# A change to a kernel

A Trainium2 kernel in raw Bass. Each change is traced through the code before it is run; then its result is given, and at the end why.

## The inputs

From the reference program:

~~~python
kernel_name = 'mk_flamingo_gated_d2_seqx_r8_5d1c3a'
~~~

The reference program's inputs, by name, type and shape:

~~~text
x: float32 [64, 64, 256]
ctx_2048: float32 [64, 64, 256]
g_xattn: float32 [2]
g_ffn: float32 [2]
L0_xattn_Wq: float32 [256, 256]
L0_xattn_bq: float32 [256]
L0_xattn_Wk: float32 [256, 256]
L0_xattn_bk: float32 [256]
L0_xattn_Wv: float32 [256, 256]
L0_xattn_bv: float32 [256]
L0_xattn_Wo: float32 [256, 256]
L0_xattn_bo: float32 [256]
L0_ffn_gate_w: float32 [16, 256]
L0_ffn_gate_b: float32 [16]
L0_ffn_w1: float32 [16, 176, 256]
L0_ffn_b1: float32 [16, 176]
L0_ffn_w2: float32 [16, 256, 176]
L0_ffn_b2: float32 [16, 256]
L0_ffn_w3: float32 [16, 176, 256]
L0_ffn_b3: float32 [16, 176]
L0_ffn_ws1: float32 [352, 256]
L0_ffn_bs1: float32 [352]
L0_ffn_ws2: float32 [256, 352]
L0_ffn_bs2: float32 [256]
L0_ffn_ws3: float32 [352, 256]
L0_ffn_bs3: float32 [352]
L1_xattn_w: float32 [256]
L1_xattn_u: float32 [256]
L1_ffn_gate_weight: float32 [64, 256]
L1_ffn_gate_up_weights: float32 [64, 256, 192]
L1_ffn_down_weights: float32 [64, 96, 256]
~~~

## The kernel

This version passes the check below. Parts that the changes do not touch are left out, as marked.

~~~python
from contextlib import ExitStack
import concourse.bass as bass
from concourse import mybir
F32 = mybir.dt.float32
BF16 = mybir.dt.bfloat16
I32 = mybir.dt.int32
U32 = mybir.dt.uint32
ALU = mybir.AluOpType
ACT = mybir.ActivationFunctionType
AX = mybir.AxisListType.X
P = 128
D = 256
KC = D // P
NTOK = 64 * 64
NT = NTOK // P
GT = 4
GS = GT * P
NG = NTOK // GS
HEADS = 16
HD = D // HEADS
TB = P // HD
NN = GS // TB
BR = P // HEADS
BC = NN // BR
SEQ = 64
GB = GS // SEQ
# ... lines 27 to 31 left out
TD = 16
YB = 8
HB = 4
NB = TD // HB
# ... lines 36 to 39 left out
RS = NB
SUM_ROOM = 8
# ... lines 42 to 48 stand in the diff
        self.MH = hidden // chunks
        self.tiles = -(-(NTOK * top // P + experts - 1) // TD) * TD
# ... lines 51 to 56 left out
def flamingo(nc, x, ctxT, gates, wqkvT, bqkv, woT, bo, gate0T, gate0b, exp0, exp0b, sh1T, sh3T, sh2T, shb, bs2,
             wkv_w, wkv_u, gate1T, exp1, out):
    qkv_d = nc.dram_tensor("qkv_d", (NG, 3, D, GS), F32).ap()
    o_d = nc.dram_tensor("o_d", (NG, D, GS), F32).ap()
    x_d = nc.dram_tensor("x_d", (P, NT * D), F32).ap()
    xs_d = {L.name: nc.dram_tensor(f"xs_{L.name}", (L.tiles * P, RW), F32).ap() for L in (L0, L1)}
    void_d = nc.dram_tensor("void_d", (VE * P, RW), F32).ap()
    y_d = {L.name: nc.dram_tensor(f"y_{L.name}", (NTOK * CHOICES + VE * P, D), F32).ap() for L in (L0, L1)}
    ctx = ExitStack()
    with ctx:
# ... lines 67 to 72 left out
        def sem(name):
            return ctx.enter_context(nc.semaphore(name))
# ... lines 75 to 80 stand in the diff
        before = sb("before", [P, P], BF16)
        tgate = sb("tgate", [P, 4])
        stats = sb("stats", [P, NT, 6])
        mean = sb("mean", [P, NT])
        rstd = sb("rstd", [P, NT])
        mean_v = sb("mean_v", [P, NT])
# ... lines 87 to 96 left out
        ps = ctx.enter_context(nc.psum_tensor("ps", [P, 8, 512], F32))
        with ExitStack() as st:
            s_ = sb_in(st)
            k_diag = [s_(f"k_diag{s}", [P, TB, HEADS, NN]) for s in range(2)]
            k_end = nc.sbuf_base
# ... lines 102 to 115 stand in the diff
            n_x = s_("n_x", [P, 2, GT, D])
            a_w = s_("a_w", [P, 3 * KC, D])
# ... lines 118 to 125 stand in the diff
                ge=s_("r_ge", [P, GT, E]), s=s_("r_s", [P, GT, E]), m=s_("r_m", [P, GT, E], BF16),
                t1=s_("r_t1", [P, GT]), t2=s_("r_t2", [P, GT]), val=s_("r_val", [P, GT, CHOICES]),
# ... lines 128 to 135 left out
        with ExitStack() as st:
            s_ = sb_in(st)
            s_("h_x", [P, NB, HB, RW])
# ... lines 139 to 143 left out
            d_o = s_("d_o", [P, 2, KC, GS])
# ... lines 145 to 151 left out
            e_sg = s_("e_sg", [P, 2, GS])
            e_h = s_("e_h", [P, 3, GS])
            g0_end = nc.sbuf_base
            assert g0_end <= k_end
        with ExitStack() as st:
            s_ = sb_in(st)
            s_("h_x", [P, NB, HB, RW])
            r_l["b"] = routing(s_, L1.E)
            e_g1 = s_("e_g1", [P, KC, L1.E])
            g1_end = nc.sbuf_base
        with ExitStack() as st:
            s_ = sb_in(st)
            h_x = s_("h_x", [P, NB, HB, RW])
            h_ix = s_("h_ix", [P, NB * HB], I32)
            h_oh = s_("h_oh", [P, HB, CH1])
            h_mw = s_("h_mw", [P, HB, 2, CH1])
            h_sum = s_("h_sum", [P, NB, HB, 2])
# ... lines 169 to 172 left out
            with ExitStack() as st1:
# ... lines 174 to 176 left out
                if nc.sbuf_base < g1_end:
                    s1("gap1", [P, (g1_end - nc.sbuf_base) // 4])
                w1_base = nc.sbuf_base
                w_all1 = s1("w_all1", [P, L1.E * L1.W])
                in_front = (nc.sbuf_top - big - w1_base) // (L1.W * 4)
# ... lines 182 to 184 left out
            if nc.sbuf_base < g0_end:
                s_("gap", [P, (g0_end - nc.sbuf_base) // 4])
            w_all0 = s_("w_all0", [P, L0.E * L0.W])
            assert nc.sbuf_base <= nc.sbuf_top - big, (nc.sbuf_base, nc.sbuf_top - big)
        with ExitStack() as st:
            s_ = sb_in(st)
            s_("h_x", [P, NB, HB, RW])
            s_("routing", [P, (g1_end - nc.sbuf_base) // 4])
# ... lines 193 to 196 left out
            w_v = s_("w_v", [P, 2, KC, GS])
# ... lines 198 to 210 left out
            w_end = nc.sbuf_base
            k_a = s_("k_a", [P, GT, L0.K * D])
            assert nc.sbuf_base <= nc.sbuf_top - big, (nc.sbuf_base, nc.sbuf_top - big)
        with ExitStack() as st:
            s_ = sb_in(st)
            s_("h_x", [P, NB, HB, RW])
            c_a = s_("c_a", [P, GT, CHOICES * D])
            c_x = s_("c_x", [P, GT, D])
            assert nc.sbuf_base <= nc.sbuf_top - big
        free_first = -(-(w_end - w1_base) // (L1.W * 4))
        weight_parts = [(free_first, in_front), (0, free_first), (in_front, L1.E)]
        stage_done = sem("stage_done")
        spacer = sem("spacer")
        in_sem = sem("in_sem")
        in_count = [0]
        x_in = [sem(f"x_in{q}") for q in range(4)]
        const_ready = sem("const_ready")
        tanh_done = sem("tanh_done")
        var_ready = sem("var_ready")
        std_ready = sem("std_ready")
        xn_ready = sem("xn_ready")
# ... lines 232 to 240 stand in the diff
        sc_done = sem("sc_done")
        sub_done = sem("sub_done")
# ... lines 243 to 248 left out
        ot_ready = sem("ot_ready")
        o_st = [sem(f"o_st{s}") for s in range(2)]
        o_in = [sem(f"o_in{s}") for s in range(2)]
        op_done = sem("op_done")
# ... lines 253 to 259 stand in the diff
        front_free = sem("front_free")
        g_var = sem("g_var")
# ... lines 262 to 278 left out
        lay = {}
        for L in (L0, L1):
# ... lines 281 to 287 stand in the diff
                u_done=sem(f"u_done{n}"),
                b_done=sem(f"b_done{n}"),
# ... lines 290 to 315 left out
        wk_in = sem("wk_in")
        wk_var = sem("wk_var")
        wk_std = sem("wk_std")
        wk_xn = sem("wk_xn")
        wk_tr = sem("wk_tr")
# ... lines 321 to 327 stand in the diff
        void_in = sem("void_in")
        void1_st = sem("void1_st")
        block = ctx.enter_context(nc.Block())
        stages = ["A", "B", "G0", "H0", "M", "H1", "I1"]
# ... lines 332 to 355 left out
                room[j] = room.get(j, 0) + 1
        halves = [h_x[:, NB - 1].rearrange("p j c -> p (j c)")[:, 0:CHOICES // 2 * D], s_b[:]]
# ... lines 358 to 367 stand in the diff
                sp.dma_start(dst, src).then_inc(in_sem, 16)
# ... lines 369 to 389 stand in the diff
                for t in range(TB):
                    rows = slice(HD * t, HD * t + HD)
                    sp.dma_start(k_diag[s][rows, t], qk_v[bass.ds(g, 1), 0, t].rearrange("a d h n -> (a d) h n"))\
                      .then_inc(kq_in[s], 16)
# ... lines 394 to 400 stand in the diff
                q_load(g, s)
            def v_load(g):
                for t in range(TB):
# ... lines 404 to 416 stand in the diff
            kq_load(2, 0)
            sp.wait_ge(pv_done, 1)
# ... lines 419 to 421 left out
            with sp.Fori(1, NG // 2 - 1) as b:
# ... lines 423 to 430 left out
            def attended(g):
                sp.wait_ge(o_st[g % 2], 16 * (g // 2 + 2))
# ... lines 433 to 444 left out
            sp.dma_start(e_b[:], shb).then_inc(shared_in, 16)
            sp.dma_start(e_bs2[:], bs2.partition_broadcast(P)).then_inc(shared_in, 16)
            default_rows = xs_d["b"].rearrange("(n p r) c -> n p (r c)", p=P, r=VT)
            default_tiles = void_d[0:VT * P].rearrange("(p r) c -> p (r c)", p=P)
            end_stage(sp, "B")
            for g in range(2, NG):
                sp.wait_ge(op_done, g - 1)
                attended(g)
                e = 4 * (g - 2)
                if e < L0.E:
# ... lines 455 to 458 left out
            end_stage(sp, "G0")
# ... lines 460 to 486 left out
            def slots(L):
                q = lay[L.name]
                nb = NB_OF[L.name]
                rows = xs_d[L.name].rearrange("(n p) c -> p n c", p=P)
# ... lines 491 to 495 left out
                for m in range(max(n, max(load_at, default=0) + 1)):
                    if m < n:
# ... lines 498 to 500 left out
                        sp.dma_start(h_x[:, m % nb], rows[:, m * HB:(m + 1) * HB, :]).then_inc(q["x_in"][m % nb], 16)
                    if L is L0 and nb <= m < nb + L1.tiles // VT:
# ... lines 503 to 506 left out
            sp.wait_ge(void1_st, 16 * (L1.tiles // VT))
            end_stage(sp, "H0")
            y_of = of_tokens(L0)
            def context_in(g):
                if g >= 2:
                    sp.wait_ge(wk_vu, g - 1)
                sp.dma_start(w_v[:, g % 2], ctx_v[g]).then_inc(wk_v[g % 2], 16)
            def residual_out(g):
                sp.wait_ge(wk_yu, g + 1)
                cols = slice(g * GT * D, (g + 1) * GT * D)
# ... lines 517 to 523 stand in the diff
            for g in range(NG):
                if g:
# ... lines 526 to 536 left out
            end_stage(sp, "M")
            slots(L1)
            end_stage(sp, "H1")
# ... lines 540 to 549 left out
            end_stage(sp, "I1")
        n_load = {"A": 3, "H0": 4}
        w_count = {"a": L0.E // 4, "b": L0.E // 4 + sum(-(-(e1 - e0) // WB) for e0, e1 in weight_parts)}
        @block.gpsimd
        def _(pool):
            pool.memset(ones[:], 1.0)
            pool.memset(ones_h[:], 1.0)
            voids = k_diag[0][:].rearrange("p t h n -> p (t h n)")[:, 0:VE * RW].rearrange("p (n c) -> p n c", c=RW)
# ... lines 558 to 560 left out
            pool.affine_select(out=ident[:], in_=ones[:], pattern=[[-1, P]], compare_op=ALU.is_equal, fill=0.0,
# ... lines 562 to 570 left out
            count(voids[:, :, RW - 1], [[P, VE]], base=NTOK * CHOICES, step=1)
            for L in (L0, L1):
                for k in range(4):
                    pool.memset(place[L.name][:, k:k + 1], float(1 << L.bits * k))
# ... lines 575 to 584 stand in the diff
            def voids_in(first, last):
                for i in range(first, last):
                    pool.dma_start(default_rows[i], default_tiles).then_inc(void0_st, 16)
                    pool.wait_ge(void0_st, 16 * i + 16)
            n_void = L0.tiles // VT
            voids_in(0, n_void // 3)
            end_stage(pool, "A")
# ... lines 592 to 602 left out
            def dispatch(L):
                q = lay[L.name]
                for g in range(NG):
                    pool.wait_ge(g_slot, done[L.name] + g + 1)
                    for j in range(GT):
                        for k in range(L.K):
                            pool.indirect_dma_start(
                                xs_d[L.name], bass.IndirectOffsetOnAxis(ap=slot_of[:, g * GT + j, k:k + 1], axis=0),
                                h_x[:, g % NB, j, :], None).then_inc(q["row_st"][g % NB], 16)
            def dispatched(L):
                for s in range(NB):
                    pool.wait_ge(lay[L.name]["row_st"][s], 16 * GT * L.K * (NG // NB))
            def experts(L):
                q = lay[L.name]
                def body(b):
                    for s in range(TD):
                        i = TD * b + s
                        pool.wait_ge(q["y_done"], i + YB + 1)
                        pool.sem_inc(spacer, 1)
                        pool.indirect_dma_start(
                            y_d[L.name], bass.IndirectOffsetOnAxis(ap=h_ix[:, s:s + 1], axis=0),
# ... lines 624 to 630 left out
            end_stage(pool, "B")
            dispatch(L0)
            dispatched(L0)
            end_stage(pool, "G0")
            experts(L0)
            end_stage(pool, "H0")
# ... lines 637 to 646 left out
            end_stage(pool, "M")
            experts(L1)
            end_stage(pool, "H1")
# ... lines 650 to 685 stand in the diff
                        m = pe.matmul(ps[32 * (e // 2):32 * (e // 2) + 32, bank + c // 4, (c % 4) * P:(c % 4 + 1) * P],
                                      stationary(BR * c + e, HEADS * (1 - e % 2)), moving(BR * c + e),
                                      start=(e % 2 == 0), stop=(e % 2 == 1))
                return m
            def scores_of(g, s, b, used=True):
# ... lines 691 to 697 stand in the diff
                pe.wait_ge(o_done, g + 1)
                pe.wait_ge(ot_ready, g + 1)
                for c in range(BC):
                    m = pe.transpose(ps[:, 6 + c // 4, (c % 4) * P:(c % 4 + 1) * P],
                                     o_nm[:, c * P:(c + 1) * P], ident[:])
                m.then_inc(ot_done, 1)
            def results_of(g, back):
# ... lines 705 to 708 left out
                block_products(4, lambda n, z0: pT_pad[:, n, z0:z0 + 2 * HEADS],
                               lambda n: v_diag[:, :, :, n].rearrange("p t d -> p (t d)"))\
                    .then_inc(pv_done, 1)
            def exponentials_back(g, s):
                pe.wait_ge(exp_done, g + 1)
                for c in range(BC):
                    m = pe.transpose(ps[:, 2 + c // 4, (c % 4) * P:(c % 4 + 1) * P],
# ... lines 716 to 722 stand in the diff
            exponentials_back(1, 1)
            with pe.Fori(1, NG // 2) as b:
# ... lines 725 to 740 left out
            def turned(L, g):
                pe.wait_ge(g_norm, done[L.name] + g + 1)
                for j in range(GT):
                    for c in range(KC):
                        m = pe.transpose(ps[:, turn_bank[L.name] + c, j * P:(j + 1) * P], h_x[:, g % NB, j, c * P:(c + 1) * P],
                                         ident[:])
# ... lines 747 to 765 left out
            def experts_of_tiles(L, nth):
                pe.wait_ge(tiles_done, nth)
# ... lines 768 to 821 left out
            def experts(L, w_all):
                q = lay[L.name]
                h1 = L.H // L.NC
                def tr(i, s, b):
                    nb = NB_OF[L.name]
                    if s % HB == 0:
                        pe.wait_ge(q["x_in"][i // HB % nb], 16 * (i // HB // nb) + 16)
# ... lines 829 to 832 left out
                def up(i, s, e):
                    pe.wait_ge(q["t_ready"], i + 3)
                    for c in range(KC):
                        m = pe.matmul(ps[:, 2 + s % 2, 0:2 * L.H], h_xT[:, s % 2, c, :],
                                      w_all[:, bass.ds(e * L.W + c * 2 * L.H, 2 * L.H)],
                                      start=(c == 0), stop=(c == KC - 1))
                    m.then_inc(q["u_done"], 1)
                def turn(i, s):
                    pe.wait_ge(q["h_done"], i + 3)
                    for j in range(L.NC):
                        m = pe.transpose(ps[0:h1, 4 + s % 2, j * P:(j + 1) * P],
                                         h_h[:, s % 2, j * h1:(j + 1) * h1], ident[:])
                    m.then_inc(q["ht_done"], 1)
                def down(i, s, e):
                    pe.wait_ge(q["ht_ready"], i + 3)
                    pe.wait_ge(q["y_done"], i + YB - 1)
                    for j in range(L.NC):
                        w = h1 + (1 if L.bias and j == 0 else 0)
                        m = pe.matmul(ps[:, 6 + s % 2, 0:D], h_hT[0:w, s % 2, j, :],
                                      w_all[0:w, bass.ds(e * L.W + L.up0 + j * D, D)],
# ... lines 853 to 882 left out
            end_stage(pe, "H0")
            def last_choices_summed():
                pe.wait_ge(k_in, 16)
                for h in range(2):
                    for k in range(L0.K):
                        m = pe.matmul(ps[:, h, :], ident[:], k_a[:, 2 * h:2 * h + 2, k * D:(k + 1) * D],
                                      start=(k == 0), stop=(k == L0.K - 1))
                m.then_inc(k_done, 1)
            def differences(g, c):
# ... lines 892 to 894 left out
                for v, (a, b) in enumerate(((o_prev, o_now), (key, o_now), (o_prev, largest), (key, largest))):
# ... lines 896 to 898 left out
                    pe.matmul(ps[:, spread[n % 3], :], ident[:], a, start=True, stop=False)
                    pe.matmul(ps[:, spread[n % 3], :], minus[:], b, start=False, stop=True).then_inc(wk_less, 1)
            def keys_turned(g):
                pe.wait_ge(wk_xn, g + 1)
                for j in range(GT):
                    for c in range(KC):
                        m = pe.transpose(ps[:, 4 + c, j * P:(j + 1) * P], w_n1[:, j, c * P:(c + 1) * P], ident[:])
                m.then_inc(wk_tr, 1)
            def states_back(g):
# ... lines 908 to 910 left out
                for j in range(GT):
                    for c in range(KC):
                        m = pe.transpose(ps[:, j // 2, (j % 2) * D + c * P:(j % 2) * D + c * P + P],
# ... lines 914 to 920 stand in the diff
                if g < NG:
                    differences(g, 0)
                    differences(g, 1)
                if g:
                    turned(L1, g - 1)
                    logits(L1, g - 1, e_g1)
# ... lines 927 to 933 left out
            end_stage(pe, "M")
            experts(L1, w_all1)
            end_stage(pe, "H1")
# ... lines 937 to 975 stand in the diff
                act.wait_ge(sub_done, g + 1)
                act.activation(probs[:, s], probs[:, s], ACT.Exp).then_inc(exp_done, 1)
            def exponentials_out(g):
                act.wait_ge(pt_done, g + 1)
                act.copy(pT_pad[:, :, HEADS:2 * HEADS],
                         ps[:, 2:4, :].rearrange("p a (n h) -> p (a n) h", h=HEADS)).then_inc(pt_ready, 1)
            def results_out(g, s, b):
                act.wait_ge(ot_done, g + 1)
                act.wait_ge(o_st[s], 16 * b + 16)
                act.copy(oT[:, s].rearrange("p h n -> p n h"),
                         ps[:, 6:8, :].rearrange("p a (n h) -> p (a n) h", h=HEADS)).then_inc(ot_ready, 1)
                act.wait_ge(ot_ready, g + 2)
                act.dma_start(ost_v[bass.ds(g, 1)].rearrange("a p h n -> (a p) h n"), oT[:, s])\
                   .then_inc(o_st[s], 16)
# ... lines 990 to 992 left out
            with act.Fori(1, NG // 2) as b:
# ... lines 994 to 997 left out
            def deviations(L, g):
                act.wait_ge(g_var, done[L.name] + g + 1)
                part = slice(g * GT, g * GT + GT)
                act.activation(rstd[:, part], mean_v[:, part], ACT.Sqrt).then_inc(g_std, 1)
            def turned(L, g):
                act.wait_ge(g_tr, done[L.name] + g + 1)
                for c in range(KC):
                    m = act.copy(e_xT[:, g % 2, c, :], ps[:, turn_bank[L.name] + c, :])
# ... lines 1006 to 1010 left out
            def shared_gate(g, q):
# ... lines 1012 to 1015 left out
                act.activation(e_sg[0:w, n % 2, :], ps[0:w, 4 + 2 * (n % 2), :], ACT.Silu, bias=e_b[0:w, q:q + 1])\
# ... lines 1017 to 1022 left out
            end_stage(act, "B")
# ... lines 1024 to 1036 left out
            end_stage(act, "G0")
            def experts(L):
                q = lay[L.name]
                h1 = L.H // L.NC
                def tr(i, s):
                    act.wait_ge(q["t_done"], i + 3)
                    act.wait_ge(q["u_done"], i + 1)
                    act.copy(h_xT[:, s % 2].rearrange("p c n -> p (c n)"), ps[:, s % 2, 0:D])\
                       .then_inc(q["t_ready"], 1)
                def gate(i, s):
                    if L.bias:
# ... lines 1048 to 1051 left out
                    src = h_gu[:, s % 2, 0:L.H] if L.bias else ps[:, 2 + s % 2, 0:L.H]
                    act.activation(h_sg[:, s % 2, 0:L.H], src, ACT.Silu).then_inc(q["s_done"], 1)
                def turn(i, s):
                    act.wait_ge(q["ht_done"], i + 3)
                    act.wait_ge(q["d_done"], i + 1)
                    act.copy(h_hT[0:h1, s % 2, 0:L.NC, :].rearrange("p j n -> p (j n)"),
# ... lines 1058 to 1086 left out
            end_stage(act, "H0")
            def key_deviations(n, part):
                act.wait_ge(wk_var, n)
                act.activation(rstd[:, part], mean_v[:, part], ACT.Sqrt).then_inc(wk_std, 1)
            def scaled(g, dst):
                for j in range(GT):
                    t = g * GT + j
                    m = act.activation(dst[:, j, 0:D], x_res[:, t, :], ACT.Identity, bias=mean[:, t:t + 1],
                                       scale=rstd[:, t:t + 1])
# ... lines 1096 to 1101 left out
            def rows_normalised(g):
                act.wait_ge(g_scale, g + 1)
                scaled(g, h_x[:, g % NB]).then_inc(g_norm, 1)
            def keys_turned(g):
                act.wait_ge(wk_tr, g + 1)
                for c in range(KC):
                    m = act.copy(w_k[:, c, :, 1:SEQ + 1], ps[:, 4 + c, :].rearrange("p (b t) -> p b t", t=SEQ))
                m.then_inc(wk_k, 1)
            def decays(g, c):
                outs = (w_a2[:, c, :, 1:SEQ + 1], w_e2[:, c, :, 1:SEQ + 1], w_ex[:, c, 0], w_ex[:, c, 1])
                shifts = (w_wu[:, c:c + 1], None, None, w_wu[:, KC + c:KC + c + 1])
                for v in range(4):
                    n = 4 * (2 * g + c) + v
                    src = ps[:, spread[n % 3], :].rearrange("p (b t) -> p b t", t=SEQ)
                    act.wait_ge(wk_less, n + 1)
                    if shifts[v] is None:
                        act.activation(outs[v], src, ACT.Exp).then_inc(wk_exp, 1)
                    else:
                        act.activation(outs[v], src, ACT.Exp, bias=shifts[v]).then_inc(wk_exp, 1)
            key_deviations(1, slice(0, NT - GT))
# ... lines 1122 to 1128 stand in the diff
                    decays(g, 1)
                if g:
# ... lines 1131 to 1134 left out
                if g == 1:
                    key_deviations(2, slice(NT - GT, NT))
# ... lines 1137 to 1139 left out
            end_stage(act, "M")
            experts(L1)
            end_stage(act, "H1")
            end_stage(act, "I1")
        @block.vector
        def _(dve):
            dve.sem_inc(sh_h, 2)
            for L in (L0, L1):
                dve.sem_inc(lay[L.name]["h_done"], 2)
                dve.sem_inc(lay[L.name]["y_done"], YB)
            def group_stats(g):
                for j in range(GT):
                    t = g * GT + j
                    dve.bn_stats(stats[:, bass.ds(t, 1), :].rearrange("p a k -> p (a k)"),
                                 x_res[:, bass.ds(t, 1), :].rearrange("p a d -> p (a d)"))
            def moments(nth, have_stats=False):
                if not have_stats:
                    with dve.Fori(0, NG) as g:
# ... lines 1158 to 1161 left out
                dve.tensor_tensor(mean_v[:], stats[:, :, 2], stats[:, :, 5], ALU.add)
                dve.drain()
                dve.tensor_scalar(mean[:], mean[:], 0.5, None, ALU.mult)
                dve.tensor_scalar(mean_v[:], mean_v[:], 1.0 / D, EPS, ALU.mult, ALU.add)
                dve.tensor_tensor(tmp_t[:], tmp_t[:], tmp_t[:], ALU.mult)
                dve.drain()
                dve.scalar_tensor_tensor(mean_v[:], tmp_t[:], 0.25, mean_v[:], ALU.mult, ALU.add)\
                   .then_inc(var_ready, 1)
                dve.wait_ge(std_ready, nth)
                dve.reciprocal(rstd[:], rstd[:])
                dve.drain()
            def normed(dst, t):
# ... lines 1174 to 1197 stand in the diff
            def less_maxima(g, s, used):
                dve.wait_ge(sc_done, g + 1)
# ... lines 1200 to 1203 left out
                dve.tensor_tensor(probs[:, s].rearrange("p (n g) -> p n g", g=HEADS), by_key,
                                  smax[:].unsqueeze(2).to_broadcast([P, BC * TB, HEADS]), ALU.subtract)\
                   .then_inc(sub_done, 1)
            def their_sums(g, s):
                dve.wait_ge(exp_done, g + 1)
                dve.reduce_sum(rsum[:, s], probs[:, s].rearrange("p (n g) -> p n g", g=HEADS), AX)
# ... lines 1210 to 1226 left out
            with dve.Fori(1, NG // 2) as b:
# ... lines 1228 to 1231 left out
            def tiles_of(g, ap):
                return ap[:, bass.ds(g * GT, GT), :]
            def group_of(g, ap):
                return tiles_of(g, ap).rearrange("p t d -> p (t d)")
            def moments_of(g, ready=None):
                for t in range(g * GT, g * GT + GT):
                    dve.bn_stats(stats[:, t, :], x_res[:, t, :])
                moments_from_stats(slice(g * GT, g * GT + GT), ready)
            def moments_from_stats(part, ready):
                dve.drain()
                dve.tensor_tensor(tmp_t[:, part], stats[:, part, 1], stats[:, part, 4], ALU.subtract)
                dve.tensor_tensor(mean_v[:, part], stats[:, part, 2], stats[:, part, 5], ALU.add)
# ... lines 1244 to 1246 left out
                dve.tensor_scalar(mean_v[:, part], mean_v[:, part], 1.0 / D, EPS, ALU.mult, ALU.add)
                dve.tensor_scalar(mean[:, part], mean[:, part], 0.5, None, ALU.mult)
                dve.drain()
                dve.scalar_tensor_tensor(mean_v[:, part], tmp_t[:, part], 0.25, mean_v[:, part], ALU.mult, ALU.add)\
                   .then_inc(ready or g_var, 1)
            def normalised_rows(L, g):
                q = lay[L.name]
                part = slice(g * GT, g * GT + GT)
                if g >= NB:
                    dve.wait_ge(q["row_st"][g % NB], 16 * GT * L.K * (g // NB))
                dve.tensor_copy(h_x[:, g % NB, :, RW - CH1 - 1:RW], tail[:, part, :])
                dve.wait_ge(g_std, done[L.name] + g + 1)
                dve.reciprocal(rstd[:, part], rstd[:, part])
                dve.drain()
                for j in range(GT):
                    t = g * GT + j
                    m = dve.tensor_scalar(h_x[:, g % NB, j, 0:D], x_res[:, t, :], mean[:, t:t + 1], rstd[:, t:t + 1],
# ... lines 1264 to 1345 left out
                dve.tensor_scalar(r["on"][:], r["new"][:], 0.0, None, ALU.is_gt)
# ... lines 1347 to 1356 left out
                dve.tensor_tensor(r["on"][:], r["on"][:], r["d"][:], ALU.mult)
# ... lines 1358 to 1370 left out
            def tiles_of_experts(L, nth):
# ... lines 1372 to 1379 left out
                dve.wait_ge(tiles_sum, nth)
# ... lines 1381 to 1463 left out
            def experts(L):
                q = lay[L.name]
                nb = NB_OF[L.name]
                def compare(i):
                    slot = i // HB % nb
                    dve.wait_ge(q["x_in"][slot], 16 * (i // HB // nb) + 16)
# ... lines 1470 to 1483 left out
                def hidden(i, s, e):
                    if L.bias:
                        dve.wait_ge(q["u_done"], i + 3)
                        dve.tensor_tensor(h_gu[:, s % 2, :], ps[:, 2 + s % 2, 0:2 * L.H],
                                          w_bias[:, bass.ds(e * 2 * L.H, 2 * L.H)], ALU.add).then_inc(q["b_done"], 1)
# ... lines 1489 to 1491 left out
                    src = h_gu[:, s % 2, L.H:2 * L.H] if L.bias else ps[:, 2 + s % 2, L.H:2 * L.H]
# ... lines 1493 to 1496 left out
                def result(i, s, used):
                    if used is not None:
                        dve.wait_ge(q["y_st"][s % YB], 16 * used)
                        dve.sem_inc(spacer, 1)
# ... lines 1501 to 1588 left out
            moments_from_stats(slice(0, NT - GT), wk_var)
            end_stage(dve, "H0")
# ... lines 1591 to 1597 left out
            def scale_of(part):
                dve.reciprocal(rstd[:, part], rstd[:, part])
                dve.drain()
                return dve.scalar_tensor_tensor(mean[:, part], mean[:, part], -1.0, rstd[:, part], ALU.mult, ALU.mult)
# ... lines 1602 to 1604 left out
            def row_scales(g):
                part = slice(g * GT, g * GT + GT)
                if g >= NB:
                    dve.wait_ge(lay["b"]["row_st"][g % NB], 16 * GT * L1.K * (g // NB))
                dve.tensor_copy(h_x[:, g % NB, :, RW - CH1 - 1:RW], tail[:, part, :])
# ... lines 1610 to 1652 left out
            def residual(g):
                dve.wait_ge(wk_yt, g + 1)
                dve.scalar_tensor_tensor(group_of(g, x_res), ps[:, 0:2, :].rearrange("p a n -> p (a n)"),
                                         tgate[:, 1:2], group_of(g, x_res), ALU.mult, ALU.add).then_inc(wk_yu, 1)
                dve.drain()
# ... lines 1658 to 1664 stand in the diff
            dve.drain()
# ... lines 1666 to 1669 left out
            for g in range(NG + 1):
# ... lines 1671 to 1686 left out
                if g == 2:
                    key_scales(2, slice(NT - GT, NT))
# ... lines 1689 to 1699 left out
            end_stage(dve, "M")
            experts(L1)
            end_stage(dve, "H1")
# ... lines 1703 to 1712 left out
            end_stage(dve, "I1")
def kernel(**inputs):
# ... lines 1715 to 1737 left out
    feeds = dict(
        x=a["x"].reshape(NTOK, D),
        ctxT=np.ascontiguousarray(a["ctx_2048"].reshape(NTOK, D).T),
# ... lines 1741 to 1747 left out
        gate1T=a["L1_ffn_gate_weight"].T, exp1=exp1,
# ... lines 1749 to 1759 left out
~~~

## The check

Each version is built for the chip and then run in the instruction-level simulator with its race detector on. The run must end, and the outputs must be finite and agree with the reference within bounds. A version can fail by a data race, a semaphore race, a deadlock, NaN or inf, wrong values, a read of memory that it has not written, or a refusal by the build. The simulator fills memory that was never written with NaN and refuses most reads of bytes that still belong to an earlier tile.

## Change 1, to the kernel above

~~~diff
--- before.py
+++ after.py
@@ -42,7 +42,7 @@
 NB_OF = {"a": NB, "b": NB - 1}
 ROUND = 12582912.0
 VT = YB
-VE = 16
+VE = VT
 class Layer:
     def __init__(self, name, experts, top, hidden, chunks, bias):
         self.name, self.E, self.K, self.H, self.NC, self.bias = name, experts, top, hidden, chunks, bias
@@ -75,6 +75,8 @@
         sb = sb_in(ctx)
         big = NT * D * 4
         x_res = nc.alloc_sbuf_tensor_at("x_res", [P, NT, D], F32, offset=nc.sbuf_top - big)
+        q_room = 3 * HEADS * NN * 4
+        q_first = nc.alloc_sbuf_tensor_at("q_pad0", [P, 3 * HEADS, NN], F32, offset=nc.sbuf_top - big - q_room)
         ident = sb("ident", [P, P])
         ones = sb("ones", [P, P])
         ones_h = sb("ones_h", [P, P], BF16)
@@ -102,14 +104,14 @@
             v_diag = s_("v_diag", [P, TB, HD, NN])
             bo_row = s_("bo_row", [P, D])
             a_base = nc.sbuf_base
-            q_pad = s_("q_pad", [P, 2, 3 * HEADS, NN])
+            q_pad = [q_first, s_("q_pad1", [P, 3 * HEADS, NN])]
             probs = s_("probs", [P, 2, BC * P])
             pT_pad = s_("pT_pad", [P, NN, 3 * HEADS])
             o_nm = s_("o_nm", [P, BC * P])
             oT = s_("oT", [P, 2, HEADS, NN])
             smax = s_("smax", [P, BC * TB])
             rsum = s_("rsum", [P, 2, BC * TB])
-            assert nc.sbuf_base <= nc.sbuf_top - big
+            assert nc.sbuf_base <= nc.sbuf_top - big - q_room
         with ExitStack() as st:
             s_ = sb_in(st)
             s_("diagonals", [P, (a_base - nc.sbuf_base) // 4])
@@ -118,8 +120,9 @@
             a_b = s_("a_b", [P, 3 * KC])
             a_ctx = s_("a_ctx", [P, 2, KC, GS])
             a_xT = s_("a_xT", [P, 2, KC, GS])
-            a_out = s_("a_out", [P, 2, 3 * KC, GS])
-            assert nc.sbuf_base <= nc.sbuf_top - big
+            a_kv = s_("a_kv", [P, 2, 2 * KC, GS])
+            a_q = s_("a_q", [P, KC, GS])
+            assert nc.sbuf_base <= nc.sbuf_top - big - q_room, (nc.sbuf_base, nc.sbuf_top - big - q_room)
         def routing(s_, E):
             r = dict(
                 p=s_("r_p", [P, GT, E]), by=s_("r_by", [P, GT, E]), hot=s_("r_hot", [P, GT, E]),
@@ -232,9 +235,12 @@
         tr_done = sem("tr_done")
         xT_ready = sem("xT_ready")
         ctx_in = [sem(f"ctx_in{s}") for s in range(2)]
-        proj_done = sem("proj_done")
-        proj_out = sem("proj_out")
-        qkv_st = [sem(f"qkv_st{s}") for s in range(2)]
+        kv_done = sem("kv_done")
+        kv_out = sem("kv_out")
+        kv_st = [sem(f"kv_st{s}") for s in range(2)]
+        q_done = sem("q_done")
+        q_out = sem("q_out")
+        q_st = sem("q_st")
         pad_zero = sem("pad_zero")
         kq_in = [sem(f"kq_in{s}") for s in range(2)]
         v_in = sem("v_in")
@@ -253,7 +259,6 @@
         d_in = sem("d_in")
         bo_in = sem("bo_in")
         gate_in = sem("gate_in")
-        gate1_in = sem("gate1_in")
         shared_in = sem("shared_in")
         void0_st = sem("void0_st")
         diag_zero = sem("diag_zero")
@@ -281,7 +286,7 @@
             n = L.name
             lay[n] = dict(
                 row_st=[sem(f"row_st{n}{s}") for s in range(RS)],
-                x_in=[sem(f"x_in{n}{s}") for s in range(NB)],
+                x_in=[sem(f"x_in{n}{s}") for s in range(NB_OF[n])],
                 ix_ready=sem(f"ix_ready{n}"),
                 t_done=sem(f"t_done{n}"),
                 t_ready=sem(f"t_ready{n}"),
@@ -321,7 +326,6 @@
         wk_k = sem("wk_k")
         k_in = sem("k_in")
         k_done = sem("k_done")
-        k_used = sem("k_used")
         w_in = sem("w_in")
         x_st = sem("x_st")
         out_st = sem("out_st")
@@ -358,10 +362,11 @@
         def four_experts(eng, L, q):
             word = eng.value_load(tile_w[0:1, bass.ds(q, 1)], min_val=0, max_val=(1 << 4 * L.bits) - 1)
             return [(word >> L.bits * k) & (L.E - 1) for k in range(4)]
+        def wait_stage(eng, name):
+            eng.wait_ge(stage_done, 5 * (stages.index(name) + 1))
         def end_stage(eng, name):
-            n = stages.index(name) + 1
             eng.drain().then_inc(stage_done, 1)
-            eng.wait_ge(stage_done, 5 * n)
+            wait_stage(eng, name)
         @block.sync
         def _(sp):
             def load(dst, src):
@@ -369,21 +374,25 @@
                 in_count[0] += 1
             def loaded():
                 sp.wait_ge(in_sem, 16 * in_count[0])
+            ctx_v = ctxT.rearrange("(c p) (g n) -> g p c n", p=P, n=GS)
             x_v = x.rearrange("(t p) d -> p t d", p=P)
-            for q in range(4):
+            def a_context(g):
+                if g >= 2:
+                    sp.wait_ge(kv_done, 2 * KC * (g - 1))
+                sp.dma_start(a_ctx[:, g % 2], ctx_v[g]).then_inc(ctx_in[g % 2], 16)
+            def x_load(q):
                 part = slice(q * NT // 4, (q + 1) * NT // 4)
                 sp.dma_start(x_res[:, part, :], x_v[:, part, :]).then_inc(x_in[q], 16)
             load(a_w[:], wqkvT.rearrange("(a p) n -> p a n", p=P))
+            a_context(0)
             load(a_b[:], bqkv)
+            x_load(0)
             load(tgate[:], gates.partition_broadcast(P))
-            ctx_v = ctxT.rearrange("(c p) (g n) -> g p c n", p=P, n=GS)
-            def a_group(b, s):
-                sp.wait_ge(proj_done, 12 * b + 6 * s + 6)
-                sp.dma_start(a_ctx[:, s], ctx_v[bass.ds(2 * b + s, 1)].rearrange("a p c n -> (a p) c n"))\
-                  .then_inc(ctx_in[s], 16)
-            with sp.Fori(0, NG // 2) as b:
-                for s in range(2):
-                    a_group(b, s)
+            a_context(1)
+            for q in range(1, 4):
+                x_load(q)
+            for g in range(2, NG):
+                a_context(g)
             qk_v = qkv_d.rearrange("u j (h d) (t n) -> u j t d h n", h=HEADS, t=TB)
             v_v = qkv_d.rearrange("u j (g d) (t n) -> u j t g d n", g=HEADS, t=TB)
             def k_load(g, s):
@@ -394,7 +403,7 @@
             def q_load(g, s):
                 for t in range(TB):
                     rows = slice(HD * t, HD * t + HD)
-                    sp.dma_start(q_pad[rows, s, HEADS:2 * HEADS],
+                    sp.dma_start(q_pad[s][rows, HEADS:2 * HEADS],
                                  qk_v[bass.ds(g, 1), 2, t].rearrange("a d h n -> (a d) h n")).then_inc(kq_in[s], 16)
             def kq_load(g, s):
                 k_load(g, s)
@@ -404,13 +413,14 @@
                     sp.dma_start(v_diag[HEADS * t:HEADS * t + HEADS, t],
                                  v_v[bass.ds(g, 1), 1, t].rearrange("a g d n -> (a g) d n")).then_inc(v_in, 16)
             sp.wait_ge(diag_zero, 1)
-            sp.wait_ge(qkv_st[0], 16 * 2)
+            sp.wait_ge(kv_st[0], 16 * 3)
             k_load(0, 0)
             v_load(0)
-            sp.wait_ge(qkv_st[1], 16 * 2)
+            sp.wait_ge(q_st, 16 * 2)
+            q_load(0, 0)
+            sp.wait_ge(kv_st[1], 16 * 3)
             k_load(1, 1)
             end_stage(sp, "A")
-            q_load(0, 0)
             q_load(1, 1)
             sp.dma_start(bo_row[:], bo.partition_broadcast(P)).then_inc(bo_in, 16)
             sp.wait_ge(sc_done, 1)
@@ -517,7 +527,7 @@
                 sp.dma_start(x_d[:, cols], x_res[:].rearrange("p t d -> p (t d)")[:, cols]).then_inc(x_st, 16)
             sp.dma_start(w_wu[:, 0:KC], wkv_w).then_inc(wk_in, 16)
             sp.dma_start(w_wu[:, KC:2 * KC], wkv_u).then_inc(wk_in, 16)
-            sp.dma_start(e_g1[:], gate1T.rearrange("(c p) n -> p c n", p=P)).then_inc(gate1_in, 16)
+            sp.dma_start(e_g1[:], gate1T.rearrange("(c p) n -> p c n", p=P)).then_inc(wk_in, 16)
             context_in(0)
             context_in(1)
             sp.dma_start(k_a[:], y_of[NG - 1, :, :, 0:L0.K * D]).then_inc(k_in, 16)
@@ -575,10 +585,10 @@
             count(tail[:, :, 1:CH1], [[P * CHOICES, NT], [1, CHOICES]], step=CHOICES)
             pool.drain().then_inc(const_ready, 4)
             pool.dma_start(void_d.rearrange("(n p) c -> p n c", p=P), voids).then_inc(void_in, 16)
+            pool.memset(k_diag[1][:], 0.0)
+            pool.memset(v_diag[:], 0.0)
             pool.wait_ge(void_in, 16)
-            for s in range(2):
-                pool.memset(k_diag[s][:], 0.0)
-            pool.memset(v_diag[:], 0.0)
+            pool.memset(k_diag[0][:], 0.0)
             pool.drain().then_inc(diag_zero, 1)
             default_rows = xs_d["a"].rearrange("(n p r) c -> n p (r c)", p=P, r=VT)
             default_tiles = void_d[0:VT * P].rearrange("(p r) c -> p (r c)", p=P)
@@ -650,36 +660,46 @@
             end_stage(pool, "I1")
         @block.tensor
         def _(pe):
-            pe.sem_inc(tr_done, 2)
-            pe.sem_inc(proj_done, 12)
             for L in (L0, L1):
                 for name in ("t_done", "u_done", "ht_done", "d_done"):
                     pe.sem_inc(lay[L.name][name], 2)
-            def transposes(n, s):
-                pe.wait_ge(xn_ready, n + 1)
-                pe.wait_ge(xT_ready, n + 1)
+            def transposes(g):
+                pe.wait_ge(xn_ready, g + 1)
+                if g:
+                    pe.wait_ge(xT_ready, g)
                 for j in range(GT):
                     for c in range(KC):
-                        m = pe.transpose(ps[:, c, j * P:(j + 1) * P], n_x[:, s, j, c * P:(c + 1) * P], ident[:])
+                        m = pe.transpose(ps[:, c, j * P:(j + 1) * P], n_x[:, g % 2, j, c * P:(c + 1) * P], ident[:])
                 m.then_inc(tr_done, 1)
+            def projection(j, src):
+                for c in range(KC):
+                    m = pe.matmul(ps[:, 2 + j, :], a_w[:, (j // KC) * KC + c, (j % KC) * P:(j % KC) * P + P],
+                                  src[:, c, :], start=(c == 0), stop=(c == KC - 1))
+                return m
+            def keys_and_values(g):
+                pe.wait_ge(ctx_in[g % 2], 16 * (g // 2) + 16)
+                for j in range(2 * KC):
+                    if g:
+                        pe.wait_ge(kv_out, 2 * KC * (g - 1) + j + 1)
+                    projection(j, a_ctx[:, g % 2]).then_inc(kv_done, 1)
+            def queries(g):
+                pe.wait_ge(xT_ready, g + 1)
+                for j in range(KC):
+                    if g:
+                        pe.wait_ge(q_out, KC * (g - 1) + j + 1)
+                    projection(2 * KC + j, a_xT[:, g % 2]).then_inc(q_done, 1)
             pe.wait_ge(const_ready, 4)
             pe.wait_ge(in_sem, 16 * n_load["A"])
-            with pe.Fori(0, NG // 2) as b:
-                for s in range(2):
-                    g = 2 * b + s
-                    transposes(g, s)
-                    pe.wait_ge(ctx_in[s], 16 * b + 16)
-                    for j in range(3 * KC):
-                        if j == 2 * KC:
-                            pe.wait_ge(xT_ready, g + 2)
-                        pe.wait_ge(proj_out, 6 * g + j + 1)
-                        src = a_ctx if j < 2 * KC else a_xT
-                        for c in range(KC):
-                            m = pe.matmul(ps[:, 2 + j, :],
-                                          a_w[:, (j // KC) * KC + c, (j % KC) * P:(j % KC) * P + P],
-                                          src[:, s, c, :], start=(c == 0), stop=(c == KC - 1))
-                        m.then_inc(proj_done, 1)
-            end_stage(pe, "A")
+            for g in range(3):
+                keys_and_values(g)
+            transposes(0)
+            for g in range(NG):
+                if g + 3 < NG:
+                    keys_and_values(g + 3)
+                if g + 1 < NG:
+                    transposes(g + 1)
+                queries(g)
+            pe.drain().then_inc(stage_done, 1)
             def block_products(bank, stationary, moving):
                 for c in range(BC):
                     for e in range(BR):
@@ -691,7 +711,7 @@
                 pe.wait_ge(kq_in[s], 16 * 2 * TB * b + 16 * 2 * TB)
                 if used:
                     pe.wait_ge(sub_done, g)
-                block_products(0, lambda n, z0: q_pad[:, s, z0:z0 + 2 * HEADS, n],
+                block_products(0, lambda n, z0: q_pad[s][:, z0:z0 + 2 * HEADS, n],
                                lambda n: k_diag[s][:, :, :, n].rearrange("p t h -> p (t h)"))\
                     .then_inc(sc_done, 1)
             def results_back(g):
@@ -716,7 +736,10 @@
                                      probs[:, s, c * P:(c + 1) * P], ident[:])
                 m.then_inc(pt_done, 1)
             pe.wait_ge(pad_zero, 1)
+            pe.wait_ge(xT_ready, NG)
             scores_of(0, 0, 0, False)
+            wait_stage(pe, "A")
+            pe.wait_ge(pad_zero, 2)
             exponentials_back(0, 0)
             scores_of(1, 1, 0)
             results_of(0, False)
@@ -914,7 +937,7 @@
                                          w_y[:, c].rearrange("p b t -> p (b t)")[:, j * P:(j + 1) * P], ident[:])
                 m.then_inc(wk_yt, 1)
             keys_turned(0)
-            pe.wait_ge(gate1_in, 16)
+            pe.wait_ge(wk_in, 48)
             for g in range(NG + 1):
                 if g:
                     states_back(g - 1)
@@ -937,39 +960,56 @@
             end_stage(pe, "I1")
         @block.scalar
         def _(act):
-            act.sem_inc(xT_ready, 1)
-            act.sem_inc(proj_out, 6)
             act.sem_inc(ot_ready, 1)
             for s in range(2):
-                act.sem_inc(qkv_st[s], 16)
                 act.sem_inc(o_st[s], 16)
             for L in (L0, L1):
                 act.sem_inc(lay[L.name]["t_ready"], 2)
                 act.sem_inc(lay[L.name]["ht_ready"], 2)
-            def std(nth):
-                act.wait_ge(var_ready, nth)
-                act.activation(rstd[:], mean_v[:], ACT.Sqrt).then_inc(std_ready, 1)
+            kv_v = qkv_d.rearrange("u j (c p) n -> u p (j c) n", p=P)
+            def keys_and_values_out(g):
+                s = g % 2
+                if g >= 2:
+                    act.wait_ge(kv_st[s], 16 * (g // 2))
+                for j in range(2 * KC):
+                    act.wait_ge(kv_done, 2 * KC * g + j + 1)
+                    act.activation(a_kv[:, s, j, :], ps[:, 2 + j, :], ACT.Identity, bias=a_b[:, j:j + 1])\
+                       .then_inc(kv_out, 1)
+                act.wait_ge(kv_out, 2 * KC * (g + 1))
+                act.dma_start(kv_v[g, :, 0:2 * KC], a_kv[:, s]).then_inc(kv_st[s], 16)
+            def queries_out(g):
+                if g:
+                    act.wait_ge(q_st, 16 * g)
+                for j in range(KC):
+                    act.wait_ge(q_done, KC * g + j + 1)
+                    act.activation(a_q[:, j, :], ps[:, 2 + 2 * KC + j, :], ACT.Identity,
+                                   bias=a_b[:, 2 * KC + j:2 * KC + j + 1]).then_inc(q_out, 1)
+                act.wait_ge(q_out, KC * (g + 1))
+                act.dma_start(kv_v[g, :, 2 * KC:3 * KC], a_q[:]).then_inc(q_st, 16)
+            def rows_turned(g):
+                act.wait_ge(tr_done, g + 1)
+                if g >= 2:
+                    act.wait_ge(q_done, KC * (g - 1))
+                for c in range(KC):
+                    m = act.copy(a_xT[:, g % 2, c, :], ps[:, c, :])
+                m.then_inc(xT_ready, 1)
             act.wait_ge(in_sem, 16 * n_load["A"])
             act.activation(tgate[:], tgate[:], ACT.Tanh).then_inc(tanh_done, 1)
-            std(1)
-            qkv_v = qkv_d.rearrange("u j (c p) n -> u p (j c) n", p=P)
-            with act.Fori(0, NG // 2) as b:
-                for s in range(2):
-                    g = 2 * b + s
-                    act.wait_ge(proj_done, 6 * g + 6)
-                    act.wait_ge(tr_done, g + 3)
-                    act.copy(a_xT[:, s, 0, :], ps[:, 0, :])
-                    act.copy(a_xT[:, s, 1, :], ps[:, 1, :]).then_inc(xT_ready, 1)
-                    act.wait_ge(qkv_st[s], 16 * b + 16)
-                    for j in range(3 * KC):
-                        act.wait_ge(proj_done, 6 * g + j + 13)
-                        act.activation(a_out[:, s, j, :], ps[:, 2 + j, :], ACT.Identity,
-                                       bias=a_b[:, j:j + 1]).then_inc(proj_out, 1)
-                    act.wait_ge(proj_out, 6 * g + 12)
-                    act.dma_start(qkv_v[bass.ds(g, 1)].rearrange("a p j n -> (a p) j n"), a_out[:, s])\
-                       .then_inc(qkv_st[s], 16)
+            keys_and_values_out(0)
+            keys_and_values_out(1)
+            act.wait_ge(var_ready, 1)
+            act.activation(rstd[:], mean_v[:], ACT.Sqrt).then_inc(std_ready, 1)
+            keys_and_values_out(2)
+            rows_turned(0)
+            for g in range(NG):
+                if g + 3 < NG:
+                    keys_and_values_out(g + 3)
+                if g + 1 < NG:
+                    rows_turned(g + 1)
+                queries_out(g)
             for s in range(2):
-                act.wait_ge(qkv_st[s], 16 * (NG // 2 + 1))
+                act.wait_ge(kv_st[s], 16 * (NG // 2))
+            act.wait_ge(q_st, 16 * NG)
             end_stage(act, "A")
             ost_v = o_d.rearrange("u (h d) (t n) -> u (d t) h n", h=HEADS, t=TB)
             def exponentials(g, s):
@@ -1122,7 +1162,7 @@
             act.wait_ge(wk_pad, 1)
             keys_normalised(0)
             keys_turned(0)
-            act.wait_ge(wk_in, 32)
+            act.wait_ge(wk_in, 48)
             for g in range(NG + 1):
                 if g < NG:
                     decays(g, 0)
@@ -1174,24 +1214,26 @@
                 return dve.tensor_scalar(dst, x_res[:, bass.ds(t, 1), :].rearrange("p a d -> p (a d)"),
                                          mean[:, bass.ds(t, 1)], rstd[:, bass.ds(t, 1)],
                                          ALU.subtract, ALU.mult)
-            def norm_group(n, g, s):
-                dve.wait_ge(tr_done, n + 1)
-                dve.sem_inc(spacer, 1)
+            def norm_group(g):
+                if g >= 2:
+                    dve.wait_ge(tr_done, g - 1)
                 for j in range(GT):
-                    m = normed(n_x[:, s, j, :], g * GT + j)
+                    m = normed(n_x[:, g % 2, j, :], g * GT + j)
                 m.then_inc(xn_ready, 1)
+            for side in (slice(0, HEADS), slice(2 * HEADS, 3 * HEADS)):
+                dve.memset(q_pad[0][:, side], 0.0)
+            dve.drain().then_inc(pad_zero, 1)
             for q in range(4):
                 dve.wait_ge(x_in[q], 16)
                 for g in range(q * NG // 4, (q + 1) * NG // 4):
                     group_stats(g)
             dve.drain()
             moments(1, have_stats=True)
-            with dve.Fori(0, NG // 2) as b:
-                for s in range(2):
-                    norm_group(2 * b + s, 2 * b + s, s)
+            for g in range(NG):
+                norm_group(g)
             end_stage(dve, "A")
             for side in (slice(0, HEADS), slice(2 * HEADS, 3 * HEADS)):
-                dve.memset(q_pad[:, :, side], 0.0)
+                dve.memset(q_pad[1][:, side], 0.0)
                 dve.memset(pT_pad[:, :, side], 0.0)
             dve.drain().then_inc(pad_zero, 1)
             by_key = ps[:, 0:2, :].rearrange("p a (n g) -> p (a n) g", g=HEADS)
@@ -1658,7 +1700,7 @@
                 moments_of(g)
             key_scales(1, slice(0, NT - GT))
             no_rows_yet(L1)
-            dve.wait_ge(wk_in, 32)
+            dve.wait_ge(wk_in, 48)
             dve.wait_ge(wk_pad, 1)
             dve.memset(w_max[:], 1.0)
             dve.tensor_scalar(minus[:], ident[:], -1.0, None, ALU.mult)
~~~

### Trace

1. Hunks in order.
   - `VE` goes from 16 to `VT` = 8: `void_d`, `y_d`, `voids`.
   - `q_first` is placed below `x_res`; `q_pad` becomes a list of two tensors.
   - `a_out` splits into `a_kv` and `a_q`.
   - `proj_*` and `qkv_st` become `kv_*` and `q_*`. `gate1_in` and `k_used` go. `x_in` is sized by `NB_OF`.
   - `wait_stage` is split out of `end_stage`.
   - Sync: the context loads are unrolled; `q_load(0, 0)` moves into stage A.
   - Pool: memsets of `k_diag[1]` and `v_diag` move before the `void_in` wait.
   - PE: the pipeline is unrolled (banks 0-1, 2-5, 6-7), and `scores_of(0)` comes before the stage wait.
   - ACT: the matching unrolled loop. DVE: `pad_zero` in two steps, `norm_group` unrolled.
   - `wk_in` waits become 48.

2. `VE` = 8. `default_tiles` reads `void_d[0:VT*P]`, 1024 rows, exactly the new size. The void index repeats every 8 tiles, as it did when only the first 8 of 16 were copied. The largest index is NTOK*CHOICES + 1023, inside `y_d`. Reuse by tile i+8 follows `y_st[s % YB]` with YB = 8. Closed.

3. Space. NN = 64, so `q_room` = 3*16*64*4 = 12288 bytes. In stage A the stack holds diagonals 99328, `n_x` 8192, `a_w` 6144, `a_b` 24 (padded a little), `a_ctx` 8192, `a_xT` 8192, `a_kv` 16384 and `a_q` 4096, about 150.6 KB. With `q_room` that is about 162.8 KB, against about 154.7 KB before. Stage B needs 99328+24576+8192+12288+4096+8192+768 = 157440 both before and after. The new peak is thus about 5.4 KB over stage B's. The Trainium skill's page on SBUF gives about 208 KiB usable; less `big` 32768 this leaves 180224, so roughly 17 KB for the persistent tensors. The printed ones (`ident`, `ones`, `ones_h`, `before`, `stats`, the means) come to about 3 KB. Lines 87 to 96 are left out, so the total cannot be formed, but the printed part leaves ample room.

4. Do the bytes of `q_pad[0]` meet another live tensor? In A and B the asserts keep the stack below `sbuf_top - big - q_room`. The printed loads of `w_all0` (`e = 4 * (g - 2)`) come after `end_stage(sp, "B")`, when the last score matmul has drained. `x_res` lies above. No overlap in time.

5. Context loads. `a_context(2)` waits `kv_done` ≥ 4, the four projections of group 0. `a_context(4)` waits 12 (groups 0-2), `a_context(7)` waits 24 (groups 0-5), so slot 1 is free of group 5. The earlier increment of the same `ctx_in[s]` was already awaited by PE, so 16, 32, 48 and 64 are unambiguous. `in_sem` still gets three loads, and the readers wait for 48.

6. PE against ACT, first trips. PE: kv0, kv1, kv2, tr0, then kv3, tr1, q0, then kv4, tr2, q1. ACT: kv0, kv1, sqrt, kv2, rows0, then kv3, rows1, q0, the same order. kv1 at j = 0 waits `kv_out` ≥ 1, which is bank 2 of group 0 evacuated. tr1 waits `xT_ready` ≥ 1, banks 0-1 copied. q1 waits `q_out` ≥ 1 and ≥ 2, banks 6 and 7. ACT rows2 waits `q_done` ≥ 2, so `a_xT[0]` has been read by q0, which PE issues before tr2.
   Can the sqrt wait form a cycle? DVE's `var_ready` depends only on `x_in`, whose DMAs Sync issues before `a_context(2)`. No cycle.
   Last trips: g = 4 does kv7; g = 6 does tr7 with `xT_ready` ≥ 7; g = 7 does q7 with `xT_ready` ≥ 8. ACT makes 8 increments. Counts match.

7. DVE. `norm_group(2)` waits `tr_done` ≥ 1, transposes(0), the last reader of `n_x[0]`. `norm_group(7)` waits 6, transposes(5). The initial 2 on `tr_done` is gone, and ACT's wait is now g + 1 in place of g + 3. `rstd` follows `std_ready`, the reciprocal and a drain. Closed by `dve.wait_ge(tr_done, g - 1)`.

8. Stores. `a_kv[:, 0]` is rewritten for g = 2 after `kv_st[0]` ≥ 16, for g = 6 after 48. `a_q` at g waits `q_st` ≥ 16g. Each DMA waits on ACT's own `kv_out` or `q_out`, so the activations are complete. In `kv_v` the (j c) merge is regular: stride D*GS = 2*P*GS. Columns 0-3 are keys and values, 4-5 queries, matching `qk_v` index 2.
   `sp.wait_ge(kv_st[0], 48)` covers groups 0, 2 and 4; only group 0 is needed. `q_st` ≥ 32 covers groups 0 and 1. The Trainium skill's DMA page warns that two DMAs in flight on one semaphore blur a count; here ACT waits for the previous full count before each issue, so none overlap. ACT's final waits, 64, 64 and 128, match 4, 4 and 8 stores.

9. Early `scores_of(0, 0, 0, False)`. It needs `kq_in[0]` ≥ 256: `k_load` gives 8 DMAs and `q_load` 8, all before Sync's end of A. PE increments `stage_done` before those matmuls, so what could other engines touch after stage A?
   - Sync's `q_load(1, 1)` and DVE's memset write `q_pad[1]`, not `q_pad[0]`.
   - `kq_load(2, 0)` comes after `sc_done` ≥ 1.
   - DVE reads banks 0-1 after `sc_done`.
   - ACT's last read of banks 0-1 is ordered by `pe.wait_ge(xT_ready, NG)`. ACT may still read banks 6-7, which are other banks.
   - The side heads of `q_pad[0]` are zeroed before `pad_zero` reaches 1, the middle by all eight `q_load` row blocks.
   Nothing unordered remains.

10. PE then waits stage A and `pad_zero` ≥ 2. `q_pad[1]` and `pT_pad` overlay stage A buffers, and DVE clears them only after its `end_stage`. PE reads them after 2. `stage_done` cannot reach a B increment before all five A increments, so 5 has one meaning. PE gives exactly one A increment.

11. Pool. While the void DMA reads `k_diag[0]`, only `k_diag[1]` and `v_diag` are cleared; `k_diag[0]` follows `void_in` ≥ 16. `diag_zero` follows a drain, and Sync waits it before `k_load` and `v_load`.

12. `wk_in` now has three DMAs in flight on one semaphore, so only the total is meaningful. PE, ACT and DVE all wait 48 = 3*16. `x_in` has NB-1 entries for L1, and `slots`, `tr` and `compare` index modulo `NB_OF`. Semaphores: seven removed, seven added. Whether a left-out line names `k_used` cannot be seen.

13. Weighing. No fault is found. The riskiest new access is PE's read of `q_pad[0]` and write of banks 0-1 before the stage barrier, closed by `pe.wait_ge(xT_ready, NG)` together with `pad_zero` ≥ 1 and `kq_in[0]` ≥ 256. The remaining doubt is the stage A space assert, whose persistent part is partly unseen. The forecast is a pass.

Verdict before the run: it passes the check (chance of passing: 85 in 100).

### Result

The version failed with a data race.

~~~text
RaceCondition: Single-core race (core 0)
WRITE(w_all0_1) without proper synchronization with prior op READ(oT_1) that updates o_st0 to 80, but this WRITE only waited on o_st0 >= 64. Both are SDMA packets (numbered per (queue, engine) ring, over the whole run, in the order their producers registered them): prior is packets on HWDGE queue of Activation (qActDynamicHW) engines 0,1,2,3,4,5,6,7,8,9,10,11,12,13,14,15 (#22 on engine 0); current is packets on HWDGE queue of SP (qSPDynamicHW) engines 0,1,2,3,4,5,6,7,8,9,10,11,12,13,14,15 (#225 on engine 0): different DMA queues, and nothing but a waited semaphore orders packets across queues. [cut]
Prior Instruction I-27328 : ACT DMACopy wait:S[ot_ready]>=8 out=[dt.float32@o_d_set+786432:[[64, 128], [8192, 16], [1, 64]]] in=[dt.float32@oT_1_set:[[2048, 128], [64, 16], [1, 64]]] queue=qActDynamicHW mode=Copy oob_is_err=True cce_op=AluOpType.bypass single_packet=False ant_dge_precooked=True  update:S[o_st0]+=16
Current Instruction I-476 :  SP DMACopy out=[dt.float32@w_all0_1_set+14592:[[19456, 128], [1216, 4], [1, 1216]]] in=[dt.float32@in_exp0_set+1867776:[[1216, 128], [155648, 4], [1, 1216]]] queue=qSPDynamicHW mode=Copy oob_is_err=True cce_op=AluOpType.bypass single_packet=False ant_dge_precooked=True  update:S[w_in]+=16
~~~

## Trying a fix

The message sets a write of `w_all0` by Sync against an ACT store that reads `oT[0]` and lifts `o_st0` to 80, while Sync had waited only for 64. The wait `ot_ready` >= 8 and the count 80 mark the store of group 6. The write starts at element 14592 = 12*1216, so it is expert load `e` = 12 at g = 5, where `attended(4)` was the last wait on `o_st0`. ACT's drain does not wait for its DMAs. With `q_pad[0]` moved out, `oT` starts at `a_base`+36864 instead of `a_base`+49152, within reach of this load. The cause is the `q_pad = [q_first, ...]` line. `oT[1]`, store 7, may be reached too. A repair must finish both last stores before this load; padding `oT` back would spend 12288 bytes of partly unseen space.

~~~diff
--- before.py
+++ after.py
@@ -462,4 +462,7 @@
                 attended(g)
                 e = 4 * (g - 2)
+                if e == 12:
+                    for s in range(2):
+                        sp.wait_ge(o_st[s], 16 * (NG // 2 + 1))
                 if e < L0.E:
                     sp.dma_start(w_all0[:, e * L0.W:(e + 4) * L0.W].rearrange("p (e n) -> p e n", e=4),
~~~

Each `o_st` starts at 16 and gains four stores, so 80 means that all reads of both `oT` halves have ended. The earlier loads end at least 19456 bytes lower: since load 12 cleared the old `oT`, they stay below the new one. The stores likely stand in ACT's stage B and need nothing from Sync's later loads, so a deadlock is unlikely. No space changes. A later fault in stages M or H1 that this race hid remains possible. Chance of passing: 87 in 100.

The patched version passed the check.

The run confirms that no race is left in the simulator; the patched version was not run on a chip. It does not test the two waits apart, nor show whether load 12 reaches `oT[1]`. The patch cures the fault; this load, and what Sync issues behind it, now wait for the last stores. That ACT's last stores stand in stage B is a guess at left-out lines. The placement of `oT` is another place to mend.

## Why change 1 failed

Here only a wait on a full completion count orders Sync's DMA after ACT's, in line with the Trainium skill's DMA page; `end_stage(act, "B")` drains ACT but never waits `o_st`. The wait was already missing from the passing kernel, where placement protected it: `oT` likely lay past the end of `w_all0`. A chip has no order there either, so a late store could send weight bytes to `o_d`; not run.

The trace in hindsight. Step 4 stopped too soon. It asked only about the bytes of `q_pad[0]`, and dismissed `w_all0` because its loads come after `end_stage(sp, "B")`, which is enough for `q_pad[0]`, whose last readers are matmuls. It did not ask what else had moved once only `s_("q_pad1", [P, 3 * HEADS, NN])` stayed in the stack. For `oT` the barrier is not enough, since its last reader is a DMA, `act.dma_start(...)` with `.then_inc(o_st[s], 16)`.

The printed shapes put `oT` at 99328 + 12288 + 8192 + 12288 + 4096 = 136192 bytes above the persistent tensors, against 148480 before. `assert g0_end <= k_end` caps `g0_end` at 65536 on that scale; a `w_all0` starting there and holding 16 experts of 4864 bytes would end at 143360, between the two. Comparing `attended`'s counts with the final 80 then shows the gap. Step 13 ranked the early `q_pad[0]` read as riskiest; the message does not name it.

To carry over. When a change shrinks or moves one buffer in a stack of overlaid SBUF tensors, recompute the addresses of all tensors behind it, and for each new overlap find what orders the new tensor's first write after the last accesses to the old one. Where such an access is a DMA on another engine's HWDGE queue, a wait on its full completion count gives that order, by the engine that issues the write or by one that it is ordered behind; an engine drain and stage barrier do not give it.
